# A change to a kernel

A Trainium2 kernel in raw Bass for eight cores. Each change is traced through the code before it is run; then its result is given, and at the end why.

## The inputs

From the reference program:

~~~python
kernel_name = 'mk_recurrent_d1_jaxref_1024_8ab2b6'
def setup_inputs(seed: int = 0):
    np.random.seed(seed)
    _w = jnp.asarray
    def _L0_attn_setup():
        import jax, jax.numpy as jnp
        import numpy as np
        D_MODEL = 1024
        NUM_HEADS = 16
        D_K = D_MODEL // NUM_HEADS
        ROPE_THETA = 10000.0
        def _apply_rope(t):
            S, dk = (t.shape[-2], t.shape[-1])
            inv_freq = 1.0 / ROPE_THETA ** (jnp.arange(0, dk, 2) / dk)
            angles = jnp.outer(jnp.arange(S), inv_freq)
            cos = jnp.repeat(jnp.cos(angles), 2, axis=-1).astype(t.dtype)
            sin = jnp.repeat(jnp.sin(angles), 2, axis=-1).astype(t.dtype)
            t_even = t[..., 0::2]
            t_odd = t[..., 1::2]
            t_rot = jnp.stack([-t_odd, t_even], axis=-1).reshape(t.shape)
            return t * cos + t_rot * sin
        key = jax.random.key(seed)
        kx, kq, kk, kv, ko = jax.random.split(key, 5)
        B, S = (4, 2048)
        std = (2.0 / (D_MODEL + D_MODEL)) ** 0.5
        def w(k):
            return jax.random.truncated_normal(k, -3.0, 3.0, (D_MODEL, D_MODEL), jnp.float32) * std
        return {'x': jax.random.normal(kx, (B, S, D_MODEL), jnp.float32), 'Wq': w(kq), 'Wk': w(kk), 'Wv': w(kv), 'Wo': w(ko)}
    _L0_attn_in = _L0_attn_setup()
    def _L0_ffn_setup():
        import jax, jax.numpy as jnp
        import numpy as np
        B, S, H, F, G = (8, 2048, 1024, 4096, 128)
        EPS = 1e-05
        def _dequant(q, scales, g):
            K, N = q.shape
            w = (q.astype(jnp.float32) - 128.0).reshape(K // g, g, N) * scales[:, None, :]
            return w.reshape(K, N)
        key = jax.random.key(seed)
        ks = jax.random.split(key, 8)
        x = jax.random.normal(ks[0], (B, S, H), dtype=jnp.float32)
        ln_gamma = jnp.ones((H,), jnp.float32)
        ln_beta = jnp.zeros((H,), jnp.float32)
        fc1_q = jax.random.randint(ks[1], (H, F), 0, 256, dtype=jnp.int32)
        fc2_q = jax.random.randint(ks[2], (F, H), 0, 256, dtype=jnp.int32)
        fc1_scales = jax.random.uniform(ks[3], (H // G, F), jnp.float32) * 0.02 + 0.001
        fc2_scales = jax.random.uniform(ks[4], (F // G, H), jnp.float32) * 0.02 + 0.001
        fc1_bias = jax.random.normal(ks[5], (F,), jnp.float32) * 0.02
        fc2_bias = jax.random.normal(ks[6], (H,), jnp.float32) * 0.02
        return {'x': x, 'ln_gamma': ln_gamma, 'ln_beta': ln_beta, 'fc1_q': fc1_q, 'fc1_scales': fc1_scales, 'fc1_bias': fc1_bias, 'fc2_q': fc2_q, 'fc2_scales': fc2_scales, 'fc2_bias': fc2_bias}
    _L0_ffn_in = _L0_ffn_setup()
    _d = {
        "L0_attn_x": _L0_attn_in["x"],
        "L0_attn_Wq": _L0_attn_in["Wq"],
        "L0_attn_Wk": _L0_attn_in["Wk"],
        "L0_attn_Wv": _L0_attn_in["Wv"],
        "L0_attn_Wo": _L0_attn_in["Wo"],
        "L0_ffn_ln_gamma": _L0_ffn_in["ln_gamma"],
        "L0_ffn_ln_beta": _L0_ffn_in["ln_beta"],
        "L0_ffn_fc1_q": _L0_ffn_in["fc1_q"],
        "L0_ffn_fc1_scales": _L0_ffn_in["fc1_scales"],
        "L0_ffn_fc1_bias": _L0_ffn_in["fc1_bias"],
        "L0_ffn_fc2_q": _L0_ffn_in["fc2_q"],
        "L0_ffn_fc2_scales": _L0_ffn_in["fc2_scales"],
        "L0_ffn_fc2_bias": _L0_ffn_in["fc2_bias"],
    }
    _x0 = _d["L0_attn_x"]
    _d["L0_attn_x"] = jax.random.normal(jax.random.fold_in(jax.random.key(seed), 1), (8, 2048, 1024), dtype=_x0.dtype)
    del _x0
    return _d
~~~

## The kernel

This version passes the check below. Parts that the changes do not touch are left out, as marked.

~~~python
import numpy as np
import ml_dtypes
from contextlib import ExitStack
import concourse.bass as bass
import concourse.mybir as mybir
from concourse.bass_utils import run_bass_kernel_spmd
F32 = mybir.dt.float32
BF16 = mybir.dt.bfloat16
I32 = mybir.dt.int32
AF = mybir.ActivationFunctionType
ALU = mybir.AluOpType
AX = mybir.AxisListType
S = 2048
D = 1024
H = 16
DK = 64
F = 4096
NT = S // 128
NCH = D // 128
NFC = F // 128
NP = H // 2
EPS = 1e-5
LN8 = float(np.log(0.125))
BASE = 16896
TOP = 229344
class Eng:
    def __init__(self, sem):
        self.sem = sem
        self.n = 0
        self.items = []
        self.seen = {}
    def do(self, fn):
        self.items.append(fn)
    def tick(self, fn):
        self.n += 1
        self.items.append(lambda e: fn(e).then_inc(self.sem, 1))
        return (self.sem, self.n)
    def wait(self, *toks):
        for tok in toks:
            if tok is None:
                continue
            sem, v = tok
            if self.seen.get(sem.num, 0) >= v:
                continue
            self.seen[sem.num] = v
            self.items.append(lambda e, sem=sem, v=v: e.wait_ge(sem, v))
    def dma(self, slot, out, in_):
        slot.n += 16
        self.items.append(lambda e: e.dma_start(out=out, in_=in_).then_inc(slot.sem, 16))
        return (slot.sem, slot.n)
class Slot:
    def __init__(self, sem):
        self.sem = sem
        self.n = 0
def fap(t, dims, offset=0):
    return bass.AP(t, offset, [[t.shape[1], 128]] + [list(d) for d in dims])
def build_nc():
    nc = bass.Bass("TRN2", target_bir_lowering=False)
    nc.sbuf_base = TOP
    x_d = nc.dram_tensor("x", [S, D], F32, kind="ExternalInput")
    wq_d = nc.dram_tensor("wq", [NP * 128, D], F32, kind="ExternalInput")
    wk_d = nc.dram_tensor("wk", [NP * 128, D], F32, kind="ExternalInput")
    wv_d = nc.dram_tensor("wv", [D, D], F32, kind="ExternalInput")
    wo_d = nc.dram_tensor("wo", [D, D], F32, kind="ExternalInput")
    gam_d = nc.dram_tensor("ln_gamma", [128, NCH], F32, kind="ExternalInput")
    bet_d = nc.dram_tensor("ln_beta", [128, NCH], F32, kind="ExternalInput")
    q1_d = nc.dram_tensor("fc1_q", [NFC * 128, D], I32, kind="ExternalInput")
    s1_d = nc.dram_tensor("fc1_scales", [NFC, D], F32, kind="ExternalInput")
    b1_d = nc.dram_tensor("fc1_bias", [128, NFC], F32, kind="ExternalInput")
    q2_d = nc.dram_tensor("fc2_q", [F, D], I32, kind="ExternalInput")
    s2_d = nc.dram_tensor("fc2_scales", [NFC, D], F32, kind="ExternalInput")
    b2_d = nc.dram_tensor("fc2_bias", [D], F32, kind="ExternalInput")
    ang_d = nc.dram_tensor("angles", [96, S], F32, kind="ExternalInput")
    idn_d = nc.dram_tensor("ident", [128, 128], F32, kind="ExternalInput")
    msk_d = nc.dram_tensor("cmask", [128, 128], F32, kind="ExternalInput")
    out_d = nc.dram_tensor("out", [S, D], F32, kind="ExternalOutput")
    y_d = nc.dram_tensor("y_spill", [8 * 128, NFC * 256], BF16, kind="Internal")
    w1_d = nc.dram_tensor("w1_deq", [NFC * 128, D], BF16, kind="Internal")
    w2_d = nc.dram_tensor("w2_deq", [F, D], BF16, kind="Internal")
    g2_d = nc.dram_tensor("g2_row", [16, 128], F32, kind="Internal")
    def at(name, cols, dt, off):
        return nc.alloc_sbuf_tensor_at(name, [128, cols], dt, offset=off).ap().tensor
    pos = [BASE]
    def const(name, cols, dt, size):
        off = pos[0]
        pos[0] += (cols * size + 31) // 32 * 32
        return at(name, cols, dt, off)
    gam = const("gam", NCH, F32, 4)
    bet = const("bet", NCH, F32, 4)
    b1 = const("b1", NFC, F32, 4)
    b2h = const("b2h", D, F32, 4)
    idn = const("idn", 128, BF16, 2)
# ... lines 93 to 96 left out
    ones_row = const("ones_row", 128, BF16, 2)
    mv = const("mv", 2 * NT, F32, 4)
    bst = const("bst", 24, F32, 4)
    r1 = const("r1", NT, F32, 4)
    lnv = const("lnv", NT, F32, 4)
    nb = const("nb", NT, F32, 4)
    g2t = const("g2t", NT, F32, 4)
    g2b = const("g2b", 128, F32, 4)
    eps = const("eps", 1, F32, 4)
# ... lines 106 to 113 left out
    def region(size):
        off = pos[0]
        pos[0] += size
        assert pos[0] <= TOP, pos[0]
        return off
    RA, RB, RC = region(32768), region(32768), region(32768)
    RD = region(16384)
    RE = region(20480)
    RF = region(12288)
    RG = region(18432)
    RH = region(8192)
    RI = region(8192)
    RK = region(20480)
    xn = at("xn", NCH * S, BF16, RA)
    v_tm = at("v_tm", NT * D, BF16, RB)
    o_fm = at("o_fm", NP * S, BF16, RC)
    qb = [[at(f"qk{i}{j}", S, BF16, RD + 8192 * i + 4096 * j) for j in range(2)] for i in range(2)]
# ... lines 131 to 154 left out
    wo = at("wo_sb", NCH * D, BF16, RG)
    ybuf = [at("ybuf0", NFC * 256, BF16, RK), at("ybuf1", NFC * 256, BF16, RA),
            at("ybuf2", NFC * 256, BF16, RA + 16384)]
    xt = [at(f"xt{i}", D, F32, RI + 4096 * i) for i in range(2)]
    tf = [at(f"tf{i}", D, F32, RH + 4096 * i) for i in range(2)]
    with ExitStack() as es:
        def sem(name):
            return es.enter_context(nc.semaphore(name))
        PE, VE, SC, GP, SP = (Eng(sem(n)) for n in ("cPE", "cVE", "cSC", "cGP", "cSP"))
        def slot(name):
            return Slot(sem(name))
        ps = [es.enter_context(nc.psum_tensor(f"ps{i}", [128, 1024], F32)) for i in range(4)]
        fb = [ps[3][:, 0:512], ps[3][:, 512:1024]]
        sl_c, sl_cp, sl_cm = slot("sC"), slot("sCP"), slot("sCM")
        sl_x = [slot(f"sX{i}") for i in range(8)]
# ... lines 170 to 188 left out
        def later(n, fn):
            put_off.append((now[0] + n, fn))
        def step():
            now[0] += 1
            heavy[0] = False
            due = [p for p in put_off if p[0] <= now[0]]
            for p in due:
                put_off.remove(p)
            for p in due:
                p[1]()
# ... lines 199 to 210 left out
        def load_wqk(m, wait=None):
            GP.wait(wait)
            GP.dma(sl_w[m % 2], wqk[m % 2][0][:], wq_d[128 * m:128 * (m + 1), :])
            return GP.dma(sl_w[m % 2], wqk[m % 2][1][:], wk_d[128 * m:128 * (m + 1), :])
# ... lines 215 to 217 left out
        def load_x(t):
            if t >= 5:
                SP.wait(t_xn[t - 5])
            t_x[t] = SP.dma(sl_x[t % 8], xbuf[t % 8][:], x_d[128 * t:128 * (t + 1), :])
# ... lines 222 to 234 left out
        def norm(t):
            xb, xo = xbuf[t % 8], xnb[t % 2]
            VE.wait(t_r1[t])
            tok = VE.tick(lambda e: e.tensor_scalar(
                nb[:, t:t + 1], mv[:, 2 * t:2 * t + 1], r1[:, t:t + 1], -1.0, ALU.mult, ALU.mult))
            SC.wait(tok, t_T.get(t - 2))
            t_xn[t] = SC.tick(lambda e: e.activation(
                xo[:], xb[:], AF.Identity, bias=nb[:, t:t + 1], scale=r1[:, t:t + 1]))
        def transp(t):
            xo = xnb[t % 2]
            pt = fb[t % 2].bitcast(BF16)
            PE.wait(t_xn[t], t_idn, t_ev.get(t - 2))
            for fc in range(NCH):
                fn = (lambda fc: lambda e: e.transpose(
                    pt[:, 128 * fc:128 * (fc + 1)], xo[:, 128 * fc:128 * (fc + 1)], idn[:]))(fc)
                if fc < NCH - 1:
                    PE.do(fn)
                else:
                    t_T[t] = PE.tick(fn)
        def to_xn(t):
            pt = fb[t % 2].bitcast(BF16)
            SC.wait(t_T[t])
            t_ev[t] = SC.tick(lambda e: e.activation(
                fap(xn, [[S, NCH], [1, 128]], offset=128 * t),
                pt.rearrange("p (a b) -> p a b", b=128), AF.Copy))
# ... lines 260 to 267 left out
        def take_bank():
            b = f_next[0] % 2
            f_next[0] += 1
            PE.wait(f_free[b])
            return b
        def side_bank():
            b = f_next[0] % 2
            PE.wait(f_free[b])
            return b
        def unit(m, j, tg, bank=None, free=None):
            state = {}
            def one(fc):
# ... lines 280 to 299 left out
                t_unit[(m, j, tg)] = tok
                VE.wait(tok, t_rope.get((m - 1, j)))
                t_raw[(m, j, tg)] = VE.tick(lambda e: e.tensor_copy(raw[j][:, 512 * tg:512 * (tg + 1)], p))
                if bank is None:
# ... lines 304 to 313 left out
        def load_wv(p):
            t_wv[p] = GP.dma(sl_wv[p], fap(wv[p], [[256, NCH], [1, 256]]),
                             bass.AP(wv_d, 256 * p, [[D, 128], [128 * D, NCH], [1, 256]]))
        def v_unit(p, t2, bank=None, free=None, put=None):
# ... lines 318 to 340 left out
                def out():
                    VE.wait(tok)
                    t_v[(p, t2)] = VE.tick(lambda e: e.tensor_copy(
                        fap(v_tm, [[D, 2], [1, 256]], offset=2 * D * t2 + 256 * p),
                        z.rearrange("p (a b) -> p a b", b=256)))
                    if bank is None:
                        f_free[state["b"]] = t_v[(p, t2)]
# ... lines 348 to 352 left out
        def swap(m, j):
            GP.wait(t_raw[(m, j, 3)], t_rope.get((m - 1, j)))
            for a, b in ((0, 32), (32, 0), (64, 96), (96, 64)):
                t_swap[(m, j)] = GP.dma(sl_sw[j], swp[j][a:a + 32, :], raw[j][b:b + 32, :])
        def square(m, j):
            VE.wait(t_raw[(m, j, 3)], t_sqf[0])
            t_sq[(m, j)] = VE.tick(lambda e: e.tensor_mul(sq[:], raw[j][:], raw[j][:]))
        def norm_mm(m, j):
            b = side_bank()
            src = sqb if (m, j) == (0, 1) else sq
            PE.wait(t_sq[(m, j)], t_gp0)
            for tg in range(4):
                fn = (lambda tg: lambda e: e.matmul(
                    ps[3][32 * tg:32 * (tg + 1), 512 * b:512 * (b + 1)], hsel[:],
                    src[:, 512 * tg:512 * (tg + 1)], start=True, stop=True,
                    tile_position=(0, 32 * tg), skip_group_check=True))(tg)
                if tg < 3:
                    PE.do(fn)
                else:
                    tok = PE.tick(fn)
            if src is sq:
                t_sqf[0] = tok
            VE.wait(tok)
            if j == 0:
                VE.wait(t_trn.get(m - 1))
            t_nm[(m, j)] = VE.tick(lambda e: e.reduce_max(nm[:, j:j + 1], fb[b], axis=AX.X))
            f_free[b] = t_nm[(m, j)]
        def bound_rows(m):
            b = side_bank()
            PE.wait(t_nm[(m, 0)], t_nm[(m, 1)], t_c)
            PE.do(lambda e: e.transpose(ps[3][0:1, 512 * b:512 * b + 128], nm[:, 0:1], idn_f[:]))
            tok = PE.tick(lambda e: e.transpose(ps[3][0:1, 512 * b + 128:512 * b + 256], nm[:, 1:2], idn_f[:]))
            t_trn[m] = tok
            VE.wait(tok)
            tok = VE.tick(lambda e: e.reduce_max(
                nm2[0:1, 0:2], ps[3][0:1, 512 * b:512 * b + 256].rearrange("p (a b) -> p a b", b=128), axis=AX.X))
            f_free[b] = tok
            VE.wait(tok)
            tok = VE.tick(lambda e: e.tensor_scalar(
                nm2[0:1, 2:3], nm2[0:1, 0:1], nm2[0:1, 1:2], 1e-18, ALU.mult, ALU.max))
            SC.wait(tok, t_gp0)
            tok = SC.tick(lambda e: e.activation(nm2[0:1, 3:4], nm2[0:1, 2:3], AF.Ln))
            SC.wait(tok)
            tok = SC.tick(lambda e: e.activation(nm2[0:1, 2:3], nm2[0:1, 3:4], AF.Exp, scale=0.5,
                                                 bias=ln8[0:1, 0:1]))
            VE.wait(tok)
            t_stb[m] = VE.tick(lambda e: e.tensor_scalar(
                stb[0:1, 0:1], nm2[0:1, 2:3], 1.0, -1.0, ALU.add, ALU.mult))
        def bound_bc(m):
            b = side_bank()
            PE.wait(t_stb[m])
            tok = PE.tick(lambda e: e.matmul(fb[b][:, 0:1], ones_row[0:1, :], stb[0:1, 0:1], start=True, stop=True))
            VE.wait(tok)
            t_neg[m] = VE.tick(lambda e: e.tensor_copy(negub[:, m:m + 1], fb[b][:, 0:1]))
            f_free[b] = t_neg[m]
        def rope(m, j):
            def by_sin():
                heavy[0] = True
                VE.wait(t_swap[(m, j)], t_cos)
                VE.do(lambda e: e.tensor_mul(swp[j][:], swp[j][:], sin_t[:]))
            def by_cos():
                heavy[0] = True
                tok = VE.tick(lambda e: e.tensor_mul(raw[j][:], raw[j][:], cos_t[:]))
                later(max(1, 1 + 20 * (m - 1) - now[0]), lambda: add(tok))
            def add(tok):
                heavy[0] = True
                VE.wait(tok, t_last_s.get(m - 2))
                t_rope[(m, j)] = VE.tick(lambda e: e.tensor_add(qb[m % 2][j][:], raw[j][:], swp[j][:]))
            by_sin()
            later(1, by_cos)
        t_s7, t_sq7, t_rope7, t_neg7, t_nm7, t_stb7 = {}, {}, {}, {}, {}, {}
        def quarter7(j, tg):
            lo, hi = 512 * tg, 512 * (tg + 1)
            GP.wait(t_raw[(NP - 1, j, tg)], t_rope[(NP - 2, j)])
            for a, b in ((0, 32), (32, 0), (64, 96), (96, 64)):
                t_s7[tg] = GP.dma(sl_s7[tg], swp[j][a:a + 32, lo:hi], raw[j][b:b + 32, lo:hi])
            VE.wait(t_sqf[0], t_raw[(NP - 1, j, tg)])
            t_sq7[(tg, j)] = VE.tick(lambda e: e.tensor_mul(
                sq[:, 512 * j:512 * (j + 1)], raw[j][:, lo:hi], raw[j][:, lo:hi]))
            if j == 1:
                later(3, lambda: products7(tg))
        def products7(tg):
            heavy[0] = True
            lo, hi = 512 * tg, 512 * (tg + 1)
            VE.wait(t_s7[tg], t_last_s[NP - 3])
            toks = []
            for j in range(2):
                VE.do((lambda j: lambda e: e.tensor_mul(swp[j][:, lo:hi], swp[j][:, lo:hi], sin_t[:, lo:hi]))(j))
                toks.append(VE.tick((lambda j: lambda e: e.tensor_mul(
                    raw[j][:, lo:hi], raw[j][:, lo:hi], cos_t[:, lo:hi]))(j)))
            for j in range(2):
                VE.wait(toks[j])
                t_rope7[tg] = VE.tick((lambda j: lambda e: e.tensor_add(
                    qb[(NP - 1) % 2][j][:, lo:hi], raw[j][:, lo:hi], swp[j][:, lo:hi]))(j))
            t_rope[(NP - 1, 1)] = t_rope7[tg]
        def norm7(tg):
            b = side_bank()
            PE.wait(t_sq7[(tg, 0)], t_sq7[(tg, 1)])
            for j in range(2):
                fn = (lambda j: lambda e: e.matmul(
                    ps[3][32 * j:32 * (j + 1), 512 * b:512 * (b + 1)], hsel[:], sq[:, 512 * j:512 * (j + 1)],
                    start=True, stop=True, tile_position=(0, 32 * j), skip_group_check=True))(j)
                if j == 0:
# ... lines 456 to 458 left out
            VE.wait(t_sqf[0])
            t_nm7[tg] = VE.tick(lambda e: e.reduce_max(nm7[0:64, tg:tg + 1], ps[3][0:64, 512 * b:512 * (b + 1)],
                                                       axis=AX.X))
            f_free[b] = t_nm7[tg]
        def rows7(tg):
            b = side_bank()
            PE.wait(t_nm7[tg])
            tok = PE.tick(lambda e: e.transpose(ps[3][0:1, 512 * b:512 * b + 64], nm7[0:64, tg:tg + 1],
                                                idn_f[0:64, 0:64]))
            VE.wait(tok)
            new = run7[0:1, 0:2] if tg == 0 else run7[0:1, 2:4]
            tok = VE.tick(lambda e: e.reduce_max(
                new, ps[3][0:1, 512 * b:512 * b + 64].rearrange("p (a b) -> p a b", b=32), axis=AX.X))
            f_free[b] = tok
            VE.wait(tok)
# ... lines 474 to 476 left out
            tok = VE.tick(lambda e: e.tensor_scalar(
                nm2[0:1, 2:3], run7[0:1, 0:1], run7[0:1, 1:2], 1e-18, ALU.mult, ALU.max))
            SC.wait(tok)
            tok = SC.tick(lambda e: e.activation(nm2[0:1, 3:4], nm2[0:1, 2:3], AF.Ln))
# ... lines 481 to 484 left out
            t_stb7[tg] = VE.tick(lambda e: e.tensor_scalar(
                stb[0:1, 0:1], nm2[0:1, 2:3], 1.0, -1.0, ALU.add, ALU.mult))
        def bc7(tg):
            b = side_bank()
            PE.wait(t_stb7[tg])
            tok = PE.tick(lambda e: e.matmul(fb[b][:, 0:1], ones_row[0:1, :], stb[0:1, 0:1], start=True, stop=True))
            VE.wait(tok)
            t_neg7[tg] = VE.tick(lambda e: e.tensor_copy(negub7[:, tg:tg + 1], fb[b][:, 0:1]))
            f_free[b] = t_neg7[tg]
# ... lines 494 to 503 left out
        def qk0(j, tg):
            p = ps[2][:, 512 * j:512 * (j + 1)]
            PE.wait(t_wqk[0], t_ev[4 * tg + 3], t_raw.get((0, j, tg - 1)))
            for fc in range(NCH):
                fn = (lambda fc: lambda e: e.matmul(
                    p, wqk[0][j][:, 128 * fc:128 * (fc + 1)], xn[:, S * fc + 512 * tg:S * fc + 512 * (tg + 1)],
                    start=(fc == 0), stop=(fc == NCH - 1)))(fc)
                if fc < NCH - 1:
                    PE.do(fn)
                else:
                    tok = PE.tick(fn)
            t_unit[(0, j, tg)] = tok
        def raw0(j, tg):
            VE.wait(t_unit[(0, j, tg)])
            t_raw[(0, j, tg)] = VE.tick(lambda e: e.tensor_copy(
                raw[j][:, 512 * tg:512 * (tg + 1)], ps[2][:, 512 * j:512 * (j + 1)]))
            GP.wait(t_raw[(0, j, tg)])
            for a, b in ((0, 32), (32, 0), (64, 96), (96, 64)):
                t_s0[tg] = GP.dma(sl_s0[tg], swp[j][a:a + 32, 512 * tg:512 * (tg + 1)],
                                  raw[j][b:b + 32, 512 * tg:512 * (tg + 1)])
        t_rope0 = {}
        def square0(tg):
            lo, hi = 512 * tg, 512 * (tg + 1)
            for j in range(2):
                dst = (sq, sqb)[j]
                VE.wait(t_raw[(0, j, tg)])
                t_sq[(0, j)] = VE.tick((lambda j, dst: lambda e: e.tensor_mul(
                    dst[:, lo:hi], raw[j][:, lo:hi], raw[j][:, lo:hi]))(j, dst))
        def rope0(tg):
            lo, hi = 512 * tg, 512 * (tg + 1)
            VE.wait(t_s0[tg], t_cos)
            toks = []
            for j in range(2):
                VE.do((lambda j: lambda e: e.tensor_mul(swp[j][:, lo:hi], swp[j][:, lo:hi], sin_t[:, lo:hi]))(j))
                toks.append(VE.tick((lambda j: lambda e: e.tensor_mul(
                    raw[j][:, lo:hi], raw[j][:, lo:hi], cos_t[:, lo:hi]))(j)))
            for j in range(2):
                VE.wait(toks[j])
                t_rope[(0, j)] = VE.tick((lambda j: lambda e: e.tensor_add(
                    qb[0][j][:, lo:hi], raw[j][:, lo:hi], swp[j][:, lo:hi]))(j))
            t_rope0[tg] = t_rope[(0, 1)]
        def v0(t2, put):
            for _, fn in v_unit(0, t2, bank=ps[t2 % 2][:, 0:512], free=t_v.get((0, t2 - 2)), put=put):
                fn()
        for t in range(NT + 2):
            if t < NT:
                stats(t)
            if 1 <= t <= NT:
                norm(t - 1)
                transp(t - 1)
            if 5 <= t + 4 < NT:
                load_x(t + 4)
            if t >= 2:
                to_xn(t - 2)
            if t == 12:
                GP.wait(t_x[12])
                load_wv(1)
                t_wqk[1] = load_wqk(1)
            if t == 10:
                for dst, src in load_c:
                    t_c = SP.dma(sl_c, dst[:], src)
            if t == 6:
                SC.wait(t_th)
                t_sin = SC.tick(lambda e: e.activation(wave[0:96, :], ang[0:96, :], AF.Sin))
                GP.wait(t_sin)
                for r in range(0, 128, 32):
                    k = 32 if r % 64 == 0 else 64
                    GP.dma(sl_tw, cos_t[r:r + 32, :], wave[0:32, :])
                    t_cos = GP.dma(sl_tw, sin_t[r:r + 32, :], wave[k:k + 32, :])
            tg, k = divmod(t - 5, 4)
            if 0 <= tg < 3:
                if k < 2:
                    qk0(k, tg)
                    later(2, (lambda k, tg: lambda: raw0(k, tg))(k, tg))
                else:
                    v0(2 * tg + k - 2, lambda out: later(2, out))
                if k == 3:
                    later(3, (lambda tg: lambda: square0(tg))(tg))
                    later(3 if tg > 0 else 5, (lambda tg: lambda: rope0(tg))(tg))
            step()
        while put_off:
            step()
        for j in range(2):
            qk0(j, 3)
        for k in range(2):
            v0(6 + k, lambda out: later(1, out))
        for j in range(2):
            raw0(j, 3)
        square0(3)
        step()
        for b in range(2):
            f_free[b] = t_ev[NT - 2 + b]
        now[0] = 0
        t_g2t = [None]
        def g2_chain():
            VE.wait(t_c, t_r1[NT - 1])
            tok = VE.tick(lambda e: e.tensor_mul(g2t[:], r1[:], r1[:]))
            VE.wait(tok)
            tok = VE.tick(lambda e: e.tensor_mul(g2t[:], g2t[:], fap(mv, [[2, NT]], offset=1)))
            SC.wait(tok)
            tok = SC.tick(lambda e: e.activation(lnv[:], g2t[:], AF.Ln, bias=eps[:, 0:1]))
            SC.wait(tok)
            tok = SC.tick(lambda e: e.activation(g2t[:], lnv[:], AF.Exp, scale=-0.5))
            t_g2t[0] = tok
            VE.do(lambda e: e.tensor_scalar_mul(b2h[:], b2h[:], 0.5))
        def g2_row():
            b = side_bank()
            PE.wait(t_g2t[0], t_c)
            tok = PE.tick(lambda e: e.transpose(ps[3][0:16, 512 * b:512 * b + 128], g2t[:, 0:16], idn_f[:]))
            VE.wait(tok)
            tok = VE.tick(lambda e: e.tensor_copy(g2b[0:16, :], ps[3][0:16, 512 * b:512 * b + 128]))
            f_free[b] = tok
            SP.wait(tok)
            t_row[0] = SP.dma(sl_g, g2_d[:], g2b[0:16, :])
        g2_chain()
        order = [("v", 1, range(0, 4)), ("q", 1, None), ("q", 2, None), ("v", 1, range(4, 6)),
                 ("q", 3, None), ("v", 1, range(6, 8)), ("q", 4, None), ("v", 2, range(0, 6)),
                 ("q", 5, None), ("v", 2, range(6, 8)), ("q", 6, None),
                 ("v", 3, range(0, 6)), ("t", 0, None), ("t", 1, None),
                 ("t", 2, None), ("v", 3, range(6, 8)), ("t", 3, None)]
        extra = [(0.0, (1.0, lambda: norm_mm(0, 0))), (4.0, (1.0, lambda: norm_mm(0, 1))),
                 (9.0, (0.2, lambda: bound_rows(0))), (20.0, (0.1, lambda: bound_bc(0))),
                 (44.0, (0.1, lambda: g2_row()))]
        units = []
        at_pos = 0.0
        for what, m, part in order:
            if what == "q":
                extra.append((at_pos + 42, (1.0, (lambda m: lambda: norm_mm(m, 0))(m))))
                extra.append((at_pos + 70, (1.0, (lambda m: lambda: norm_mm(m, 1))(m))))
                extra.append((at_pos + 76, (0.2, (lambda m: lambda: bound_rows(m))(m))))
                extra.append((at_pos + 91, (0.1, (lambda m: lambda: bound_bc(m))(m))))
                for j in range(2):
                    for tg in range(4):
                        units += unit(m, j, tg)
                at_pos += 64
            elif what == "t":
                extra.append((at_pos + 22, (0.5, (lambda m: lambda: norm7(m))(m))))
                extra.append((at_pos + 31, (0.1, (lambda m: lambda: rows7(m))(m))))
                extra.append((at_pos + 46, (0.1, (lambda m: lambda: bc7(m))(m))))
                for j in range(2):
                    units += unit(NP - 1, j, m)
                at_pos += 16
            else:
                for t2 in part:
                    units += v_unit(m, t2)
                at_pos += 8 * len(part)
        extra.sort(key=lambda x: x[0])
        fill = []
        at_pos = 0.0
        while units or extra:
            if extra and (extra[0][0] <= at_pos or not units):
                if extra[0][0] > at_pos:
                    fill.append((1.0, lambda: None))
                    at_pos += 1.0
                else:
                    fill.append(extra.pop(0)[1])
            else:
                fill.append(units.pop(0))
                at_pos += fill[-1][0]
        filled = [0.0]
        def fill_to(target):
            while fill and filled[0] + 0.5 * fill[0][0] <= target:
                cost, fn = fill.pop(0)
                filled[0] += cost
                fn()
        total = sum(c for c, _ in fill)
        lead = 40.0
        fill_to(lead)
        jobs = [(0, c) for c in range(NFC)] + [(1, c) for c in range(NFC)]
        n_att = 48
        t_dl, t_dv, t_ds = {}, {}, {}
        on_set = {}
        t_free0 = [t_xn[NT - 1], t_T[NT - 1], t_T[NT - 2], t_cos]
        def dq_set(k):
            return k % 3 if k < n_att else k % 2
        def dq_load(k):
            w, c = jobs[k]
            qd, sd = ((q1_d, s1_d), (q2_d, s2_d))[w]
            i = dq_set(k)
            if i in on_set:
                SP.wait(t_dv[on_set[i]])
            else:
                SP.wait(*t_free0)
            on_set[i] = k
            SP.dma(sl_dl[i], dqi[i][:], qd[128 * c:128 * (c + 1), :])
            t_dl[k] = SP.dma(sl_dl[i], dqs[i][:], bass.AP(sd, c * D, [[0, 128], [1, D]]))
        t_dso = {}
        def dq_do(k, dst=None):
            i = dq_set(k)
            out = dqo[i][:] if dst is None else dst
            VE.wait(t_dl[k], *t_free0)
            if dst is None:
                VE.wait(t_dso.get(i))
            t_dv[k] = VE.tick(lambda e: e.scalar_tensor_tensor(
                out, dqi[i][:], -128.0, dqs[i][:], ALU.add, ALU.mult))
        def dq_store(k):
            w, c = jobs[k]
            i = dq_set(k)
            SP.wait(t_dv[k])
            t_ds[k] = SP.dma(sl_ds[i], (w1_d, w2_d)[w][128 * c:128 * (c + 1), :], dqo[i][:])
            t_dso[i] = t_ds[k]
        def dq_next(k):
            dq_do(k)
            def after():
                dq_store(k)
                if k + 3 < n_att:
                    dq_load(k + 3)
            later(1, after)
        t_s, t_p, t_pfree = {}, {}, {}
        t_bank = [None, None]
        at_next = []
        t_o = {}
        slot_of = {}
        used = [0]
        t_exp_bank = {0: None, 1: None}
        def scores(m, qg, kt):
            half = kt % 2
            off = max(0, 128 * (kt - 4 * qg))
            n = 512 - off
            z = ps[half]
            qa, ka = qb[m % 2]
            if m == 0:
                PE.wait(t_rope0[qg])
            elif m == NP - 1:
                PE.wait(t_rope7[qg])
            else:
                PE.wait(t_rope[(m, 0)], t_rope[(m, 1)])
# ... lines 731 to 745 left out
        def probs(m, qg, kt, tok):
            half = kt % 2
            off = max(0, 128 * (kt - 4 * qg))
            n = 512 - off
            z = ps[half]
            u = used[0] % 6
            used[0] += 1
            slot_of[(m, qg, kt)] = u
            p = pbuf[u]
            bias = negub7[:, qg:qg + 1] if m == NP - 1 else negub[:, m:m + 1]
            SC.wait(tok, t_neg7[qg] if m == NP - 1 else t_neg[m], t_pfree.get(u))
            tok = SC.tick(lambda e: e.activation(
                fap(p, [[512, 2], [1, n]], offset=off), fap(z, [[512, 2], [1, n]], offset=off),
# ... lines 759 to 761 left out
        def mask(m, qg, kt):
            off = 128 * (kt - 4 * qg)
            p = pbuf[slot_of[(m, qg, kt)]]
            VE.wait(t_p[(m, qg, kt)], t_msk)
            t_p[(m, qg, kt)] = VE.tick(lambda e: e.tensor_mul(
                fap(p, [[512, 2], [1, 128]], offset=off), fap(p, [[512, 2], [1, 128]], offset=off),
                fap(msk, [[0, 2], [1, 128]])))
        def values(m, qg, c):
            K = 4 * qg + 4
            PE.wait(t_v[(m // 2, c)])
            for what in range(2):
                for kt in (2 * c, 2 * c + 1):
# ... lines 774 to 776 left out
                    if kt == 0:
                        PE.wait(t_bank[what])
                    for jj in range(2):
                        at_v = 1024 * kt + 64 * (2 * m + jj)
                        w = v_tm[:, at_v:at_v + 64] if what == 0 else ones64[:]
                        fn = (lambda what, jj, kt, p, off, w: lambda e: e.matmul(
                            ps[2][64 * jj:64 * (jj + 1), 512 * what + off:512 * (what + 1)], w,
                            p[:, 512 * jj + off:512 * (jj + 1)], start=(kt == 0), stop=(kt == K - 1),
                            tile_position=(0, 64 * jj), skip_group_check=True))(what, jj, kt, p, off, w)
# ... lines 786 to 793 left out
        def group_end(m, qg, tok):
            g = 4 * m + qg
            i = g % 2
            SC.wait(tok, t_o.get(g - 2))
            t_bank[1] = SC.tick(lambda e: e.activation(linv[i][:], ps[2][:, 512:1024], AF.Ln))
            SC.wait(t_bank[1])
            t_li = SC.tick(lambda e: e.activation(linv[i][:], linv[i][:], AF.Exp, scale=-1.0))
            def scale():
                VE.wait(t_li)
                VE.wait(t_xn[NT - 1])
                if m >= 4:
                    VE.wait(t_vmm[m - 4])
                t_o[g] = VE.tick(lambda e: e.tensor_mul(
                    o_fm[:, S * m + 512 * qg:S * m + 512 * (qg + 1)], ps[2][:, 0:512], linv[i][:]))
                t_bank[0] = t_o[g]
            at_next.append(scale)
        kinds = []
# ... lines 811 to 820 left out
        def load_g2():
            GP.wait(t_row[0])
            t_g2[0] = GP.dma(sl_gr, g2_rep[:], bass.AP(g2_d, 0, [[0, 128], [1, S]]))
        def make_h(fc):
            heavy[0] = True
            VE.wait(t_g2[0], t_c, t_unit[(NP - 1, 1, 3)])
            tok = VE.tick(lambda e: e.tensor_mul(xn[:, S * fc:S * (fc + 1)], xn[:, S * fc:S * (fc + 1)], g2_rep[:]))
            later(1, lambda: shift_h(fc, tok))
        def shift_h(fc, tok):
            VE.wait(tok)
            t_h[fc] = VE.tick(lambda e: e.tensor_scalar(
                xn[:, S * fc:S * (fc + 1)], xn[:, S * fc:S * (fc + 1)], gam[:, fc:fc + 1], bet[:, fc:fc + 1],
                ALU.mult, ALU.add))
        t_w1, t_c1 = {}, {}
        def load_w1(f):
            if f < 4:
                SP.wait(t_unit[(NP - 1, 1, 3)])
            else:
                SP.wait(t_c1[f - 4])
            if f < 3:
                SP.wait(t_ds[NFC - 1], t_ds[NFC - 2], t_ds[NFC - 3])
            t_w1[f] = SP.dma(sl_w1[f % 4], w1t[f % 4][:], w1_d[128 * f:128 * (f + 1), :])
        done = 0
# ... lines 844 to 870 left out
            if c == 0 and prev:
                values(*prev)
            exps[1]()
            if s < last_fill:
                run += w
                fill_to(lead + (total - lead) * run / weight)
            else:
                fill_to(1e9)
            if c > 0:
                values(*prev)
            prev = (m, qg, c)
            if s == 100:
                load_g2()
            if ns - 11 <= s < ns - 3:
                make_h(s - ns + 11)
            if s == ns - 4:
                for f in range(3):
                    load_w1(f)
        step()
        for kt in (2 * prev[2], 2 * prev[2] + 1):
            mask(prev[0], prev[1], kt)
        values(*prev)
        for fn in at_next:
            fn()
        while done < n_att:
            dq_next(done)
            step()
            done += 1
        t_att = (PE.sem, PE.n)
        while put_off:
            step()
        t_y, t_z = {}, {}
        t_s_free, t_z_free, t_o_out, t_fin, t_xt, t_sd = {}, {}, {}, {}, {}, {}
        def load_y(g):
            i = g % 3
            if g == 0:
                SP.wait(t_dv[len(jobs) - 1], t_ys[NFC - 4])
                t_y[g] = SP.dma(sl_y[i], ybuf[i][:, 0:256 * (NFC - 3)], y_d[0:128, 0:256 * (NFC - 3)])
                return
            if g < 3:
                SP.wait(t_c1[NFC - 1])
            else:
                SP.wait(t_z[2 * (g - 3) + 1])
            SP.wait(t_ys[NFC - 1], t_ys[NFC - 2], t_ys[NFC - 3])
            t_y[g] = SP.dma(sl_y[i], ybuf[i][:], y_d[128 * g:128 * (g + 1), :])
        t_silu, t_ys = {}, {}
        ring = [ps[i][:, 512 * j:512 * (j + 1)] for i in (0, 1) for j in (0, 1)]
        t_ring = {}
        n_ring = 0
        t_w2 = None
        t_wo = None
        for f in range(NFC):
            if f + 3 < NFC:
                load_w1(f + 3)
            if f == 0:
                GP.wait(t_o[31], t_ds[n_att - 1], t_ds[n_att - 2], t_ds[n_att - 3], t_h[NCH - 1])
                SP.wait(t_att, t_ds[n_att - 1], t_ds[n_att - 2], t_ds[n_att - 3])
                VE.wait(t_att)
                for k in range(n_att, n_att + 2):
                    dq_load(k)
            if 18 <= f < 26:
                GP.wait(t_c1[f - 2])
                t_wo = GP.dma(sl_wo, wo[:, 1024 * (f - 18):1024 * (f - 17)], wo_d[128 * (f - 18):128 * (f - 17), :])
            if f < 16:
                t_w2 = SP.dma(sl_w2, w2a[:, 1024 * f:1024 * (f + 1)], w2_d[128 * f:128 * (f + 1), :])
            if 2 <= f < 18:
                k = n_att + f - 2
                dq_do(k, w2b[:, 1024 * (f - 2):1024 * (f - 1)])
                if k + 2 < len(jobs):
                    dq_load(k + 2)
            PE.wait(t_w1[f])
            for tg in range(4):
                k = n_ring % 4
                n_ring += 1
                if k in t_ring:
                    PE.wait(t_ring[k])
                elif n_ring <= 4:
                    PE.wait(t_exp_bank[k // 2])
                for fc in range(NCH):
                    if f == 0 and tg == 0:
                        PE.wait(t_h[fc])
                    fn = (lambda k, fc, f, tg: lambda e: e.matmul(
                        ring[k], w1t[f % 4][:, 128 * fc:128 * (fc + 1)],
                        xn[:, S * fc + 512 * tg:S * fc + 512 * (tg + 1)],
                        start=(fc == 0), stop=(fc == NCH - 1)))(k, fc, f, tg)
                    if fc < NCH - 1:
                        PE.do(fn)
                    else:
                        tok = PE.tick(fn)
                SC.wait(tok, t_ys.get(f - 3), t_c)
                if f < 3:
                    SC.wait(t_att)
                t_ring[k] = SC.tick((lambda k, f, tg: lambda e: e.activation(
                    yst[f % 3][:, 512 * tg:512 * (tg + 1)], ring[k], AF.Silu, bias=b1[:, f:f + 1]))(k, f, tg))
            t_c1[f] = tok
            if f == NFC - 1:
                load_y(0)
            SP.wait(t_ring[k])
            t_ys[f] = SP.dma(sl_ys[f % 3], bass.AP(y_d, 256 * f, [[NFC * 256, 128], [128 * NFC * 256, 8], [1, 256]]),
                             fap(yst[f % 3], [[256, 8], [1, 256]]))
        def load_xt(t):
            SP.wait(t_fin.get(t - 2), t_h[NCH - 1], t_rope7[3])
            t_xt[t] = SP.dma(sl_xt[t % 2], xt[t % 2][:], x_d[128 * t:128 * (t + 1), :])
        def out_proj(t):
            z = ps[2 - 2 * (t % 2)]
            PE.wait(t_wo, t_o[31], t_s_free.get(t - 2), t_bank[0], t_bank[1], t_ring[2], t_ring[3], t_ring[0], t_ring[1])
            for hf in range(2):
                for fc in range(NCH):
                    fn = (lambda hf, fc: lambda e: e.matmul(
                        z[:, 512 * hf:512 * (hf + 1)], o_fm[:, S * fc + 128 * t:S * fc + 128 * (t + 1)],
                        wo[:, 1024 * fc + 512 * hf:1024 * fc + 512 * (hf + 1)],
                        start=(fc == 0), stop=(fc == NCH - 1)))(hf, fc)
                    if (hf, fc) == (1, NCH - 1):
                        t_sd[t] = PE.tick(fn)
                    else:
                        PE.do(fn)
        def fc2(t):
            g, i = t // 2, (t // 2) % 3
            z = ps[3 - 2 * (t % 2)]
            sp = ps[2 - 2 * (t % 2)]
            PE.wait(t_y[g], t_w2, t_dv[len(jobs) - 1], t_z_free.get(t - 2), f_free[0], f_free[1])
            u = t % 2
            xx, ff = xt[u], tf[u]
            VE.wait(t_xt[t], t_o_out.get(t - 2), t_c1[NFC - 1])
            tok = VE.tick(lambda e: e.tensor_scalar(ff[:], xx[:], mv[:, 2 * t:2 * t + 1], r1[:, t:t + 1],
                                                    ALU.subtract, ALU.mult))
            VE.wait(tok)
            t_tf = VE.tick(lambda e: e.tensor_add(ff[:], ff[:], b2h[:]))
            for hf in range(2):
                lo, hi = 512 * hf, 512 * (hf + 1)
                for f in range(NFC):
                    wt = w2a if f < 16 else w2b
                    if g == 0 and f >= NFC - 3:
                        yy = yst[f % 3][:, 128 * t:128 * (t + 1)]
                    else:
                        yy = ybuf[i][:, 256 * f + 128 * (t % 2):256 * f + 128 * (t % 2) + 128]
                    fn = (lambda f, wt, lo, hi, yy: lambda e: e.matmul(
                        z[:, lo:hi], yy,
                        wt[:, 1024 * (f % 16) + lo:1024 * (f % 16) + hi],
                        start=(f == 0), stop=(f == NFC - 1)))(f, wt, lo, hi, yy)
                    if f < NFC - 1:
                        PE.do(fn)
                    else:
                        tok = PE.tick(fn)
                if hf == 1:
                    t_z[t] = tok
                VE.wait(tok, t_tf)
                tok = VE.tick((lambda lo, hi: lambda e: e.scalar_tensor_tensor(
                    ff[:, lo:hi], z[:, lo:hi], 0.5, ff[:, lo:hi], ALU.mult, ALU.add))(lo, hi))
                t_z_free[t] = tok
                SC.wait(tok)
                t_g = SC.tick((lambda lo, hi: lambda e: e.activation(ff[:, lo:hi], ff[:, lo:hi], AF.Silu))(lo, hi))
                VE.wait(t_g, t_sd[t])
                tok = VE.tick((lambda lo, hi: lambda e: e.tensor_mul(ff[:, lo:hi], ff[:, lo:hi], sp[:, lo:hi]))(lo, hi))
                t_s_free[t] = tok
                VE.wait(tok)
                tok = VE.tick((lambda lo, hi: lambda e: e.tensor_add(ff[:, lo:hi], ff[:, lo:hi], xx[:, lo:hi]))(lo, hi))
                t_fin[t] = tok
                SP.wait(tok)
                t_o_out[t] = SP.dma(sl_o[u], out_d[128 * t:128 * (t + 1), lo:hi], ff[:, lo:hi])
        load_xt(0)
        load_xt(1)
        load_y(1)
        load_y(2)
        out_proj(0)
        out_proj(1)
        for t in range(NT):
            if t >= 2:
                out_proj(t)
            fc2(t)
            if t + 2 < NT:
                load_xt(t + 2)
            if t % 2 == 1 and t // 2 + 3 < 8:
                load_y(t // 2 + 3)
        SP.wait(t_o_out[NT - 2], t_o_out[NT - 1])
        with nc.Block("main_block") as blk:
            blk.sync(lambda e: [f(e) for f in SP.items])
            blk.scalar(lambda e: [f(e) for f in SC.items])
            blk.vector(lambda e: [f(e) for f in VE.items])
            blk.tensor(lambda e: [f(e) for f in PE.items])
            blk.gpsimd(lambda e: [f(e) for f in GP.items])
    return nc
_CONST_CACHE = {}
def _constants():
    if _CONST_CACHE:
        return _CONST_CACHE
    i = np.arange(32)
    inv_freq = 10000.0 ** (-(2.0 * i) / DK)
    ang = np.outer(inv_freq, np.arange(S, dtype=np.float64))
    def wrap(a):
        a = (a + np.pi) % (2 * np.pi) - np.pi
        return np.clip(a, -3.1415925, 3.1415925).astype(np.float32)
    s = wrap(ang)
    _CONST_CACHE.update(
        angles=np.concatenate([wrap(ang + np.pi / 2), -s, s], axis=0),
        ident=np.eye(128, dtype=np.float32),
        cmask=(np.arange(128)[:, None] <= np.arange(128)[None, :]).astype(np.float32),
        wperm=np.array([64 * h + 2 * k + par for h in range(H) for par in range(2) for k in range(32)]),
    )
    return _CONST_CACHE
def kernel(L0_attn_x, L0_attn_Wq, L0_attn_Wk, L0_attn_Wv, L0_attn_Wo,
           L0_ffn_ln_gamma, L0_ffn_ln_beta, L0_ffn_fc1_q, L0_ffn_fc1_scales,
           L0_ffn_fc1_bias, L0_ffn_fc2_q, L0_ffn_fc2_scales, L0_ffn_fc2_bias):
    c = _constants()
    x = np.ascontiguousarray(np.asarray(L0_attn_x, dtype=np.float32))
    def pairs(w):
        w = np.asarray(w, np.float32)[:, c["wperm"]].reshape(NCH, 128, NP, 128)
        return np.ascontiguousarray(w.transpose(2, 1, 0, 3).reshape(NP * 128, D))
    q1 = np.asarray(L0_ffn_fc1_q, np.int32).reshape(NCH, 128, NFC, 128)
    s1 = np.asarray(L0_ffn_fc1_scales, np.float32).reshape(NCH, NFC, 128)
    shared = {
        "wq": pairs(L0_attn_Wq),
        "wk": pairs(L0_attn_Wk),
        "wv": np.ascontiguousarray(np.asarray(L0_attn_Wv, np.float32)),
        "wo": np.ascontiguousarray(np.asarray(L0_attn_Wo, np.float32)),
        "ln_gamma": np.ascontiguousarray(np.asarray(L0_ffn_ln_gamma, np.float32).reshape(NCH, 128).T),
        "ln_beta": np.ascontiguousarray(np.asarray(L0_ffn_ln_beta, np.float32).reshape(NCH, 128).T),
        "fc1_q": np.ascontiguousarray(q1.transpose(2, 1, 0, 3).reshape(NFC * 128, D)),
        "fc1_scales": np.ascontiguousarray(s1.transpose(1, 0, 2).reshape(NFC, D)),
        "fc1_bias": np.ascontiguousarray(np.asarray(L0_ffn_fc1_bias, np.float32).reshape(NFC, 128).T),
        "fc2_q": np.ascontiguousarray(np.asarray(L0_ffn_fc2_q, np.int32)),
        "fc2_scales": np.ascontiguousarray(np.asarray(L0_ffn_fc2_scales, np.float32)),
        "fc2_bias": np.ascontiguousarray(np.asarray(L0_ffn_fc2_bias, np.float32)),
        "angles": c["angles"], "ident": c["ident"], "cmask": c["cmask"],
    }
    in_maps = [dict(shared, x=np.ascontiguousarray(x[b])) for b in range(8)]
    nc = build_nc()
    res = run_bass_kernel_spmd(nc, in_maps, core_ids=list(range(8)))
    return np.stack([res.results[b]["out"] for b in range(8)], axis=0)
~~~

## The check

Each version is built for the chip and then run in the instruction-level simulator with its race detector on. The run must end, and the outputs must be finite and agree with the reference within bounds. A version can fail by a data race, a semaphore race, a deadlock, NaN or inf, wrong values, a read of memory that it has not written, or a refusal by the build. The simulator fills memory that was never written with NaN and refuses most reads of bytes that still belong to an earlier tile.

## Change 1, to the kernel above

~~~diff
--- before.py
+++ after.py
@@ -621,8 +621,8 @@
                  ("q", 5, None), ("v", 2, range(6, 8)), ("q", 6, None),
                  ("v", 3, range(0, 6)), ("t", 0, None), ("t", 1, None),
                  ("t", 2, None), ("v", 3, range(6, 8)), ("t", 3, None)]
-        extra = [(0.0, (1.0, lambda: norm_mm(0, 0))), (4.0, (1.0, lambda: norm_mm(0, 1))),
-                 (9.0, (0.2, lambda: bound_rows(0))), (20.0, (0.1, lambda: bound_bc(0))),
+        extra = [(0.0, (1.0, lambda: norm_mm(0, 0))), (7.0, (1.0, lambda: norm_mm(0, 1))),
+                 (17.0, (0.2, lambda: bound_rows(0))), (30.0, (0.1, lambda: bound_bc(0))),
                  (44.0, (0.1, lambda: g2_row()))]
         units = []
         at_pos = 0.0
@@ -973,7 +973,9 @@
             t_xt[t] = SP.dma(sl_xt[t % 2], xt[t % 2][:], x_d[128 * t:128 * (t + 1), :])
         def out_proj(t):
             z = ps[2 - 2 * (t % 2)]
-            PE.wait(t_wo, t_o[31], t_s_free.get(t - 2), t_bank[0], t_bank[1], t_ring[2], t_ring[3], t_ring[0], t_ring[1])
+            PE.wait(t_wo, t_o[31], t_s_free.get(t - 2), t_bank[0], t_bank[1])
+            if t == 1:
+                PE.wait(t_ring[0], t_ring[1], t_ring[2], t_ring[3])
             for hf in range(2):
                 for fc in range(NCH):
                     fn = (lambda hf, fc: lambda e: e.matmul(
@@ -996,27 +998,31 @@
                                                     ALU.subtract, ALU.mult))
             VE.wait(tok)
             t_tf = VE.tick(lambda e: e.tensor_add(ff[:], ff[:], b2h[:]))
-            for hf in range(2):
-                lo, hi = 512 * hf, 512 * (hf + 1)
+            parts = [(0, 512), (512, 768), (768, 1024)] if t == NT - 1 else [(0, 512), (512, 1024)]
+            for lo, hi in parts:
+                zz = z[:, lo:hi]
+                if lo == 768:
+                    zz = ps[3][:, 0:256]
+                    PE.wait(t_z_free[t - 1])
                 for f in range(NFC):
                     wt = w2a if f < 16 else w2b
                     if g == 0 and f >= NFC - 3:
                         yy = yst[f % 3][:, 128 * t:128 * (t + 1)]
                     else:
                         yy = ybuf[i][:, 256 * f + 128 * (t % 2):256 * f + 128 * (t % 2) + 128]
-                    fn = (lambda f, wt, lo, hi, yy: lambda e: e.matmul(
-                        z[:, lo:hi], yy,
+                    fn = (lambda f, wt, lo, hi, yy, zz: lambda e: e.matmul(
+                        zz, yy,
                         wt[:, 1024 * (f % 16) + lo:1024 * (f % 16) + hi],
-                        start=(f == 0), stop=(f == NFC - 1)))(f, wt, lo, hi, yy)
+                        start=(f == 0), stop=(f == NFC - 1)))(f, wt, lo, hi, yy, zz)
                     if f < NFC - 1:
                         PE.do(fn)
                     else:
                         tok = PE.tick(fn)
-                if hf == 1:
+                if hi == 1024:
                     t_z[t] = tok
                 VE.wait(tok, t_tf)
-                tok = VE.tick((lambda lo, hi: lambda e: e.scalar_tensor_tensor(
-                    ff[:, lo:hi], z[:, lo:hi], 0.5, ff[:, lo:hi], ALU.mult, ALU.add))(lo, hi))
+                tok = VE.tick((lambda lo, hi, zz: lambda e: e.scalar_tensor_tensor(
+                    ff[:, lo:hi], zz, 0.5, ff[:, lo:hi], ALU.mult, ALU.add))(lo, hi, zz))
                 t_z_free[t] = tok
                 SC.wait(tok)
                 t_g = SC.tick((lambda lo, hi: lambda e: e.activation(ff[:, lo:hi], ff[:, lo:hi], AF.Silu))(lo, hi))
~~~

### Trace

1. The diff, hunk by hunk.
 - Hunk A: `extra` moves `norm_mm(0, 1)` from 4.0 to 7.0, `bound_rows(0)` from 9.0 to 17.0 and `bound_bc(0)` from 20.0 to 30.0. It touches `ps[3]` through `side_bank`, and `nm`, `nm2`, `stb`, `negub`, `sqb`.
 - Hunk B: `out_proj` drops the four `t_ring` waits, except at t == 1. It touches `ps[2]` (even t) and `ps[0]` (odd t).
 - Hunk C: `fc2` walks `parts`. At t = 15 these are (0,512), (512,768), (768,1024), and the last writes `ps[3][:, 0:256]` after `t_z_free[14]`. `t_z` is set at `hi == 1024`, and `zz` is bound into both lambdas. Semaphore `sl_o[1]` gets a third increment at t = 15.

2. Hunk A: does `t_neg[0]` still exist when `probs(0, ...)` is built? `SC.wait(tok, ... t_neg[m] ...)` would raise a KeyError if it did not. The list starts with ("v", 1, range(0, 4)), which `at_pos += 8 * len(part)` counts as 32. In the merging loop only units advance `at_pos`, while `filled` also counts the extras. Before `bound_bc(0)` the filled cost is about 30 + 1.0 + 1.0 + 0.2 = 32.2. `fill_to(lead)` runs to 40.0 before any score, so `bound_bc(0)` is emitted there. `g2_row` at 44 remains after the lead, and `load_g2` at s == 100 is unaffected by this hunk.

3. Banks of the moved pieces. `side_bank` returns `f_next[0] % 2` without advancing, and `take_bank` advances.
 - Position 0: `norm_mm(0,0)` takes bank 0 and sets `f_free[0]` to its reduce. Unit 0 then takes bank 0 behind `PE.wait(f_free[b])`.
 - Position 7: unit 0 is still open on bank 0 (0 to 8), so the side bank is 1. It waits for `t_ev[15]`, set by `f_free[b] = t_ev[NT - 2 + b]`, and leaves `t_nm[(0,1)]` for unit 1.
 - Position 17: unit 2 (16 to 24) holds bank 0, so the side bank is 1, which unit 1 used and freed with `f_free[state["b"]] = t_v[(p, t2)]`.
 - Position 30: unit 3 (24 to 32) holds bank 1, so the side bank is 0, freed by unit 2.
 In no case does a `start=True` land in a bank with an open group. The exact item at which `v_unit` calls `out` is left out. The old positions 9 and 20 had the same relation (side bank just vacated by the preceding unit), and the new ones lie 1 and 6 cost units after a boundary, against 1 and 4 before.

4. Can another writer overtake the delayed reads? `norm_mm(0, 1)` reads `sqb`, written by `square0` under `t_sq[(0, 1)]`. It still comes before the end of the first V unit on PE, so any buffer reuse keyed on a PE tick from that end onward covers it. The placement of `sqb` is left out. `nm`: `norm_mm(1, 0)` sits at 32 + 42 = 74 and waits for `t_trn.get(0)`; `norm_mm(1, 1)` writes `nm[:, 1:2]` later on the strict FIFO VectorE, behind that wait. `nm2` and `stb`: `bound_rows(1)` comes at 108, far after 30. Its write of `stb` follows VE's earlier wait for the matmul of `bound_bc(0)`.

5. Can the delay create a cycle? `bound_bc` waits on PE for `t_stb[0]`. That comes from VE after two SC activations, which wait for VE and for `t_gp0`. All of these are emitted before the PE wait, and none depends on PE work after it. V-unit evacuations emitted between 17 and 30 need only earlier PE ticks. No cycle appears.

6. Hunk B, t = 0: z = `ps[2]`. The ring is `ps[i]` for i in (0, 1) only, so fc1 and its Silu reads never touch `ps[2]`. Its last earlier users are the attention value and sum accumulators. Their last readers are `t_o[31]` (VE, columns 0:512) and `t_bank[1]` (SC Ln, columns 512:1024), and both waits remain. The operands `wo` and `o_fm` are covered by `t_wo` and `t_o[31]`. Running while SC reads `ps[0]` or `ps[1]` means different banks: each [128, 1024] fp32 tensor is 4 KiB per partition, two 2 KiB banks. The Trainium skill's PSUM page says different banks run clean.

7. t = 1: z = `ps[0]`, with waits on `t_ring[0]` to `t_ring[3]`. These hold the tokens of f = 31, since 128 uses leave k = tg. Are other reads dependent on the removed t = 0 waits? `fc2(0)` reads `yst[f % 3]` for f = 29 to 31 and `fc2(1)` writes `ps[1]`. Both come after `out_proj(1)` in PE order, since `out_proj(0)` and `out_proj(1)` precede the loop. The waits on the ring tokens therefore cover them. Even t from 2 on uses `ps[2]` with `t_s_free[t-2]`; odd t from 3 on uses `ps[0]` likewise. That token is VE's last multiply reading sp, both halves included by FIFO order.

8. Hunk C, ordinary t (0, middle 7, 14): parts are (0,512), (512,1024), zz = `z[:, lo:hi]`, identical to the old code; `hi == 1024` matches hf == 1. `load_y` reads `t_z` only up to index 9, at g = 7.

9. t = 15: g = 7, i = 1, z = `ps[1]`, sp = `ps[0]`, u = 1. Part one fills columns 0:512, the first bank of `ps[1]`; part two fills 512:768 in its second bank. Part three fills `ps[3][:, 0:256]`. While VE reads part two, PE writes in a different bank, so no collision. Is `ps[3]` free? `fc2(14)` used it, and `t_z_free[14]` is the VE read of its second half; VE is FIFO, so the first half is read too. PE finished writing it earlier in program order. `t_z_free[14]` was emitted with t = 14 and depends on no PE work that comes after this wait, so the wait is satisfiable. No other code uses `ps[3]` after `fb`, whose `f_free` waits were passed at fc2(0).

10. Operands: the weights slice runs `1024 * (f % 16) + 768` to `+ 1024`, 256 columns matching zz; output is fp32 PSUM within one bank. `ybuf[1]` for g = 7 has columns `256 * f + 128` to `+ 256`, in range. The first matmul has `start=(f == 0)`, so it clears a bank with no live group. VE reads one PSUM tensor per instruction: `zz` in the first, `sp[:, lo:hi]` in the multiply. `lambda lo, hi, zz` and the PE lambda's `zz` argument bind the value, so late binding does not bite.

11. VE and SC chain at t = 15: each part waits for its PE token and `t_tf`, then SC for VE, VE for `t_g` and `t_sd[15]`, and the add. Slices are disjoint and cover 0:1024. Three output DMAs go on `sl_o[1]`: odd t from 1 to 13 gives 7 × 2 × 16 = 224, plus 48 makes 272. The final `SP.wait(t_o_out[NT - 1])` asks for 272, the full total, so no partial count can satisfy it. The wait at fc2(15) for 224 comes before any of the three can be issued, as they need VE's later adds.

12. Weighing: no step ends in a fault. The riskiest new access is the write of `ps[3][:, 0:256]`, closed by `PE.wait(t_z_free[t - 1])`; next is `out_proj(0)` without ring waits, closed by the ring's confinement to `ps[0]` and `ps[1]`. The remaining uncertainty is the unseen part of `v_unit` and the placement of `sqb`. The forecast is that the version passes.

Verdict before the run: it passes the check (chance of passing: 93 in 100).

### Result

The version passed the check.

## Why change 1 passed

A near version failed with a data race:

~~~text
PsumBankConflict: PSUM bank conflict (core 0): DVE READ(ps1) and the earlier PE WRITE(ps1) both use PSUM bank 3, partitions 0-31, and nothing orders them: the earlier instruction is PE instruction #6451 and engine DVE is only synchronized with PE instructions through #6430.
Prior Instruction I-10627 :  PE Matmult out=[dt.float32@ps1_set+768:[[1024, 128], [1, 256]]] in=[dt.bfloat16@w2b_123_set+4864:[[16384, 128], [1, 256]], dt.bfloat16@ybuf1_133_set+5248:[[8192, 128], [1, 128]]] start_tensor_calc=False stop_tensor_calc=False tile_size=(128, 128) tile_position=(0, 0) 
[cut]
~~~

From that version to this one:

~~~diff
--- before.py
+++ after.py
@@ -1001,4 +1001,8 @@
             parts = [(0, 512), (512, 768), (768, 1024)] if t == NT - 1 else [(0, 512), (512, 1024)]
             for lo, hi in parts:
+                zz = z[:, lo:hi]
+                if lo == 768:
+                    zz = ps[3][:, 0:256]
+                    PE.wait(t_z_free[t - 1])
                 for f in range(NFC):
                     wt = w2a if f < 16 else w2b
@@ -1007,8 +1011,8 @@
                     else:
                         yy = ybuf[i][:, 256 * f + 128 * (t % 2):256 * f + 128 * (t % 2) + 128]
-                    fn = (lambda f, wt, lo, hi, yy: lambda e: e.matmul(
-                        z[:, lo:hi], yy,
+                    fn = (lambda f, wt, lo, hi, yy, zz: lambda e: e.matmul(
+                        zz, yy,
                         wt[:, 1024 * (f % 16) + lo:1024 * (f % 16) + hi],
-                        start=(f == 0), stop=(f == NFC - 1)))(f, wt, lo, hi, yy)
+                        start=(f == 0), stop=(f == NFC - 1)))(f, wt, lo, hi, yy, zz)
                     if f < NFC - 1:
                         PE.do(fn)
@@ -1018,6 +1022,6 @@
                     t_z[t] = tok
                 VE.wait(tok, t_tf)
-                tok = VE.tick((lambda lo, hi: lambda e: e.scalar_tensor_tensor(
-                    ff[:, lo:hi], z[:, lo:hi], 0.5, ff[:, lo:hi], ALU.mult, ALU.add))(lo, hi))
+                tok = VE.tick((lambda lo, hi, zz: lambda e: e.scalar_tensor_tensor(
+                    ff[:, lo:hi], zz, 0.5, ff[:, lo:hi], ALU.mult, ALU.add))(lo, hi, zz))
                 t_z_free[t] = tok
                 SC.wait(tok)
~~~

At t = 15, `z` is `ps[1]`, and the parts (512, 768) and (768, 1024) both lie in its second 2 KiB bank. VectorE waits only for the last matmul of part two before reading, while TensorE has already gone on to part three.

The near run shows this. Its PE write is `ps1_set+768`, with `w2b` offset 4864 = 1024·4 + 768 and `ybuf1` offset 5248 = 256·20 + 128. That is f = 20 of part three, the 21st matmul after #6430, which is how far DVE is synchronized (6451 − 6430 = 21). The DVE instruction is cut off, but the message names a DVE read of `ps1` in bank 3 with DVE synchronized only through the end of part two. At t = 15 VectorE reads `ps[1]` only in the `scalar_tensor_tensor`, so this is the one over `z[:, 512:768]`. The columns are disjoint, but the bank is the same.

The message states the rule: two engines on one bank and partitions with nothing ordering them. The Trainium skill's PSUM page agrees that a different address in the same bank and quadrant still collides.

`zz = ps[3][:, 0:256]` moves part three to another bank, and both the matmul and the VectorE read use `zz`. `PE.wait(t_z_free[t - 1])` orders that write after fc2(14)'s last read of `ps[3]`; VectorE's FIFO covers the earlier half. Part two still goes to `ps[1]`, but nothing writes its bank afterwards.

Dropping the ring waits at t = 0 holds because `ring` uses only `ps[0]` and `ps[1]`, while `out_proj(0)` writes `ps[2]`.

The trace in hindsight. The forecast was right. Step 9 decided it: it put part two's read and part three's write in different banks and closed the reuse of `ps[3]` with `t_z_free[14]`.

Step 2 is false in "only units advance `at_pos`": the filler branch also runs `at_pos += 1.0`. Units remain at position 30, so its conclusion stands.

Steps 3 and 4 rested on left-out lines: the unit costs and evacuation time in `v_unit`, and the placement of `sqb`. Step 5 did not see where `t_gp0` is set. The pass reports no fault from the moved norm work in this simulator run, which settles those doubts for the checker only; no chip run is shown.

To carry over. When a PSUM evacuation is split into finer column parts so that TensorE can run ahead, check that the part being read and the part being written lie in different 2 KiB banks, and that the replacement bank's last reader is waited for.
